# A change to a kernel

A Trainium2 kernel in raw Bass. Each change is traced through the code before it is run; then its result is given, and at the end why.

## The inputs

The reference program's inputs, by name, type and shape:

~~~text
x: float32 [4, 512, 128]
ctx_1024: float32 [4, 77, 128]
mask_BxSxS2_ff1: float32 [4, 512, 77]
mask_BxS2_bf0: bool [4, 77]
mask_BxS2_bf1: bool [4, 77]
g_xattn: float32 [4]
g_ffn: float32 [4]
L0_xattn_Wq: float32 [128, 128]
L0_xattn_bq: float32 [128]
L0_xattn_Wk: float32 [128, 128]
L0_xattn_bk: float32 [128]
L0_xattn_Wv: float32 [128, 128]
L0_xattn_bv: float32 [128]
L0_ffn_W_fc: float32 [512, 128]
L0_ffn_ln_w: float32 [512]
L0_ffn_ln_b: float32 [512]
L0_ffn_W_proj: float32 [128, 512]
L1_xattn_Wq: float32 [128, 128]
L1_xattn_bq: float32 [128]
L1_xattn_Wk: float32 [128, 128]
L1_xattn_bk: float32 [128]
L1_xattn_Wv: float32 [128, 128]
L1_xattn_bv: float32 [128]
L1_xattn_Wo: float32 [128, 128]
L1_xattn_bo: float32 [128]
L1_xattn_logit_scale: float32 [16]
L1_xattn_bias_table: float32 [257, 16]
L1_ffn_gate_w: float32 [128, 64]
L1_ffn_gate_b: float32 [64]
L1_ffn_w1: float32 [64, 128, 512]
L1_ffn_b1: float32 [64, 512]
L1_ffn_w2: float32 [64, 512, 128]
L1_ffn_b2: float32 [64, 128]
L2_xattn_ln_x_g: float32 [128]
L2_xattn_ln_x_b: float32 [128]
L2_xattn_ln_l_g: float32 [128]
L2_xattn_ln_l_b: float32 [128]
L2_xattn_qn_g: float32 [64]
L2_xattn_kn_g: float32 [64]
L2_xattn_Wq: float32 [128, 1024]
L2_xattn_Wkv: float32 [128, 2048]
L2_xattn_Wout: float32 [1024, 128]
L2_xattn_bout: float32 [128]
L2_ffn_router_w: float32 [128, 8]
L2_ffn_w1: float32 [8, 128, 352]
L2_ffn_v1: float32 [8, 128, 352]
L2_ffn_w2: float32 [8, 352, 128]
L2_ffn_bias: float32 [128]
L3_xattn_Wq: float32 [128, 128]
L3_xattn_Wk: float32 [128, 128]
L3_xattn_Wv: float32 [128, 128]
L3_xattn_Wo: float32 [128, 128]
L3_xattn_q_norm_w: float32 [8]
L3_xattn_k_norm_w: float32 [8]
L3_ffn_Wg: float32 [16, 128]
L3_ffn_We_gate: float32 [16, 64, 128]
L3_ffn_We_up: float32 [16, 64, 128]
L3_ffn_We_down: float32 [16, 128, 64]
L3_ffn_Ws_gate: float32 [256, 128]
L3_ffn_Ws_up: float32 [256, 128]
L3_ffn_Ws_down: float32 [128, 256]
L3_ffn_Wsg: float32 [1, 128]
~~~

## The kernel

This version passes the check below. Parts that the changes do not touch are left out, as marked.

~~~python
from contextlib import ExitStack, contextmanager
import concourse.bass as bass
import numpy as np
from concourse import mybir
F32 = mybir.dt.float32
BF16 = mybir.dt.bfloat16
I32 = mybir.dt.int32
U32 = mybir.dt.uint32
ALU = mybir.AluOpType
ACT = mybir.ActivationFunctionType
AX = mybir.AxisListType
B, S, D = 4, 512, 128
T = B * S
P = 128
TILES = T // P
QT = S // P
SK = 77
H, DH = 16, 8
QUAD, HQ = 4, 4
ROWS = HQ * SK
CH = 3
CR = -(-ROWS // CH)
NEG = -131072.0
LN_EPS = 1e-5
LOG_EXP = "natural_log_exp_and_others"
GELU = "gelu_and_others"
def rows_of(i):
    return min(CR, ROWS - i * CR)
# ... lines 29 to 32 left out
    def sem(self, name):
        if self.phases:
            self.phases[-1].append(self.nc.alloc_semaphore(name))
            return self.phases[-1][-1]
        return self.ctx.enter_context(self.nc.semaphore(name))
# ... lines 38 to 55 left out
    c.rowmask = c.keep("rowmask", [P, CH, 32])
# ... lines 57 to 91 left out
def layer_norm(c, name, pieces, loads=None, scratch=None, eps=LN_EPS):
# ... lines 93 to 95 left out
    with ExitStack() as ctx, c.phase():
# ... lines 97 to 103 left out
        with nc.Block() as block:
# ... lines 105 to 109 left out
            def _(pe):
                def variance(i):
                    w = pieces[i][2]
                    pe.wait_ge(squared, i + 1)
                    nc.tensor.matmul(var[:, i % 4, :w], c.mean[:, :], sq[:, i % 2, :w],
                                     start=True, stop=True).then_inc(var_ready, 1)
# ... lines 116 to 175 left out
def ternary_ffn(c, name, gate, weights, more_loads):
# ... lines 177 to 181 left out
    with ExitStack() as ctx, c.phase():
# ... lines 183 to 186 left out
        def sem(n):
            return c.sem(f"{name}_{n}")
# ... lines 189 to 210 left out
        with nc.Block() as block:
# ... lines 212 to 215 left out
            def _(pe):
                def up(n):
# ... lines 218 to 327 left out
            def _(dve):
                def normal(b):
                    dve.wait_ge(rstd_ready, b + 1)
                    nc.vector.tensor_tensor(c.xn[:, tokens(b)], CY[:, b, :], rstd[:, b % 2, :],
                                            ALU.mult).then_inc(normed, 1)
                def variance(b):
                    dve.wait_ge(mu_sq, b + 1)
                    nc.vector.scalar_tensor_tensor(out=v[:, b, :], in0=MM[:, 1, :], scalar=1.0 / NJ, in1=mu2[:, :],
                                                   op0=ALU.mult, op1=ALU.subtract).then_inc(var_made, 1)
# ... lines 337 to 426 left out
    def __init__(self, c, ctx, name, E, weight, bias=None):
        self.c, self.name, self.E, self.weight, self.bias = c, name, E, weight, bias
# ... lines 429 to 523 left out
def sorted_glu_moe(c, name, gate, more_loads):
# ... lines 525 to 529 left out
    with ExitStack() as whole, c.phase():
        def sem(n):
            return c.sem(f"{name}_{n}")
# ... lines 533 to 537 left out
        with ExitStack() as ctx:
# ... lines 539 to 541 left out
            bias = sb("bias", [P, 2])
# ... lines 543 to 552 left out
            with ExitStack() as own:
# ... lines 554 to 593 left out
                with nc.Block() as block:
# ... lines 595 to 607 left out
                    def _(pe):
                        def variance(b):
                            pe.wait_ge(squared, b + 1)
                            if b >= 2:
                                pe.wait_ge(logged, b - 1)
                            nc.tensor.matmul(VAR[:, b % 2, :], c.mean[:, :], sq[:, b % 2, :], start=True,
                                             stop=True).then_inc(var_ready, 1)
# ... lines 615 to 628 left out
                        def centre(b):
                            nc.tensor.matmul(CEN[:, b, :], c.center[:, :], c.xT[:, tokens(b)], start=True,
                                             stop=True).then_inc(centred, 1)
# ... lines 632 to 665 left out
                    def _(act):
# ... lines 667 to 671 left out
                        def scale(b):
# ... lines 673 to 675 left out
                            nc.scalar.activation(lnv[:, b % 2, :], VAR[:, b % 2, :], ACT.Ln,
                                                 bias=LN_EPS).then_inc(logged, 1)
# ... lines 678 to 706 left out
                    def _(dve):
                        def normal(b):
                            dve.wait_ge(rstd_ready, b + 1)
                            nc.vector.tensor_tensor(c.xn[:, tokens(b)], CEN[:, b, :], rstd[:, b % 2, :],
                                                    ALU.mult).then_inc(normed, 1)
# ... lines 712 to 870 left out
            with nc.Block() as block:
# ... lines 872 to 893 left out
                def _(pe):
# ... lines 895 to 899 left out
                    def up(n, at):
# ... lines 901 to 1011 left out
                def _(act):
                    def keep_rows(n):
                        act.wait_ge(rows_turned, n + 1)
                        if n >= 2:
                            act.wait_ge(v_ready, n - 1)
                        nc.scalar.copy(xsT[:, n % 2, :], XT[:, 0:P]).then_inc(xs_ready, 1)
                    def wide_part(n):
# ... lines 1019 to 1021 left out
                        nc.scalar.copy(hvT[:, n % 2, 0:2 * P], HT[:, 0, 0:2 * P]).then_inc(wide_kept, 1)
# ... lines 1023 to 1047 left out
        self.gate, self.up, self.down = (sb(n, [P, 10, P]) for n in ("Wg", "Wu", "Wd"))
# ... lines 1049 to 1058 left out
def shared_moe(c, name, gate, weights, out):
# ... lines 1060 to 1063 left out
    with ExitStack() as ctx, c.phase():
# ... lines 1065 to 1068 left out
        def sem(n):
            return c.sem(f"{name}_{n}")
# ... lines 1071 to 1084 left out
        wrows = nc.dram_tensor("weight_rows", [B - 1, E, S], F32, kind="Internal").ap()
# ... lines 1086 to 1107 left out
        with nc.Block() as block:
            @block.sync
            def _(sp):
                for b in range(1, B):
# ... lines 1112 to 1114 left out
                    rows = wrows[b - 1, :, :].rearrange("(u h) t -> h u t", h=2)
# ... lines 1116 to 1125 left out
            def _(pe):
                def variance(b):
                    pe.wait_ge(squared, b + 1)
                    if b >= 2:
                        pe.wait_ge(logged, b - 1)
                    nc.tensor.matmul(BP[:, b % 2, :], c.mean[:, :], sq[:, b % 2, :], start=True,
                                     stop=True).then_inc(var_ready, 1)
# ... lines 1133 to 1211 left out
            def _(act):
                def scale(b):
# ... lines 1214 to 1216 left out
                    nc.scalar.activation(lnv[:, b % 2, :], BP[:, b % 2, :], ACT.Ln, bias=LN_EPS).then_inc(logged, 1)
# ... lines 1218 to 1225 left out
                def keep_turned(b):
                    act.wait_ge(turned, b + 1)
                    nc.scalar.copy(wf[:, b - 1, :], Y[0:E, 1, :]).then_inc(kept, 1)
# ... lines 1229 to 1255 left out
            def _(dve):
                steps = 0
                def normal(b):
                    dve.wait_ge(rstd_ready, b + 1)
                    nc.vector.tensor_tensor(c.xn[:, tokens(b)], GU[:, b, :], rstd[:, b % 2, :],
                                            ALU.mult).then_inc(normed, 1)
# ... lines 1262 to 1404 left out
def capacity_moe(c, name, gate, ring):
# ... lines 1406 to 1409 left out
    with ExitStack() as whole, c.phase():
        def sem(n):
            return c.sem(f"{name}_{n}")
# ... lines 1413 to 1415 left out
        with ExitStack() as ctx:
# ... lines 1417 to 1428 left out
            with ExitStack() as own:
# ... lines 1430 to 1463 left out
                with nc.Block() as block:
# ... lines 1465 to 1475 left out
                    def _(pe):
                        def variance(b):
                            pe.wait_ge(squared, b + 1)
                            if b >= 2:
                                pe.wait_ge(logged, b - 1)
                            nc.tensor.matmul(VAR[:, b % 2, :], c.mean[:, :], sq[:, b % 2, :], start=True,
                                             stop=True).then_inc(var_ready, 1)
# ... lines 1483 to 1519 left out
                        def centre(b):
                            nc.tensor.matmul(CEN[:, b, :], c.center[:, :], c.xT[:, tokens(b)], start=True,
                                             stop=True).then_inc(centred, 1)
# ... lines 1523 to 1549 left out
                    def _(act):
# ... lines 1551 to 1555 left out
                        def scale(b):
# ... lines 1557 to 1559 left out
                            nc.scalar.activation(lnv[:, b % 2, :], VAR[:, b % 2, :], ACT.Ln,
                                                 bias=LN_EPS).then_inc(logged, 1)
# ... lines 1562 to 1591 left out
                    def _(dve):
                        def normal(b):
                            dve.wait_ge(rstd_ready, b + 1)
                            nc.vector.tensor_tensor(c.xn[:, tokens(b)], CEN[:, b, :], rstd[:, b % 2, :],
                                                    ALU.mult).then_inc(normed, 1)
# ... lines 1597 to 1746 left out
            with nc.Block() as block:
# ... lines 1748 to 1777 left out
                def _(pe):
# ... lines 1779 to 1784 left out
                    def up(n):
# ... lines 1786 to 1883 left out
                def _(act):
                    def keep_rows(n):
# ... lines 1886 to 1888 left out
                        nc.scalar.copy(xsT[:, n % 2, :], XT[:, n % 2, 0:P]).then_inc(xs_ready, 1)
# ... lines 1890 to 1909 left out
def latent_attention(c, name, gate):
    nc, d = c.nc, c.dram
    NP, HD, NK = 8, 64, 5
    R = B * NP
    with ExitStack() as ctx, c.phase():
# ... lines 1915 to 1918 left out
        def sem(n):
            return c.sem(f"{name}_{n}")
        cn = sb("cn", [P, B * SK])
        Wq, Wk, Wv = (sb(n, [P, NP * P]) for n in ("Wq", "Wk", "Wv"))
        Wo = sb("Wo", [P, NP, P])
        vec = sb("vec", [P, 8])
        cv = sb("cv", [P, 2])
# ... lines 1926 to 1947 left out
        TP, SP = ps("TP", [P, 2, S]), ps("SP", [P, 2, S])
# ... lines 1949 to 2013 left out
        with nc.Block() as block:
# ... lines 2015 to 2025 left out
            def _(pe):
                def centre(i):
                    src, _, w, _, _, bank, _ = PIECES[i]
                    if i == 2:
                        pe.wait_ge(ms_clipped, 3)
                    if i >= 3:
                        pe.wait_ge(n_normed, i)
                    nc.tensor.matmul(bank[:, 0:w], c.center[:, :], src, start=True, stop=True).then_inc(n_centred, 1)
                def variance(i):
                    w, bank = PIECES[i][2], PIECES[i][6]
                    pe.wait_ge(n_squared, i + 1)
                    if i >= 3:
                        pe.wait_ge(n_logged, i)
                    nc.tensor.matmul(bank[:, 0:w], c.mean[:, :], n_sq(i)[:, 0:w], start=True,
                                     stop=True).then_inc(n_var, 1)
                def project(g):
# ... lines 2042 to 2049 left out
                    nc.tensor.matmul(bank[:, 1, :], Wk[:, p * P:(p + 1) * P], c.xn[:, b * S:(b + 1) * S],
                                     start=True, stop=True).then_inc(k_ready, 1)
# ... lines 2052 to 2088 left out
                def first_values(i):
# ... lines 2090 to 2103 left out
                    mm.then_inc(v_ready, 1)
# ... lines 2105 to 2109 left out
                def maxima(g, u):
                    b, p = divmod(g, NP)
                    if u == 0:
                        pe.wait_ge(q_cast, g + 1)
                        pe.wait_ge(k_cast, g + 1)
                    if g * NK + u:
                        pe.wait_ge(s_used, g * NK + u)
                    else:
                        pe.wait_ge(c_clipped, 1)
                    if g == 1 and u == 0:
                        pe.wait_ge(negm_ready, 1)
                    if u == QT and g < NP:
                        pe.wait_ge(c_cast, p // 2 + 1)
                    if u < QT:
                        for h in range(2):
                            mm = nc.tensor.matmul(SP[:, h, :], qnb[half(h), g % 4, u * P:(u + 1) * P],
                                                  knb[half(h), g % 4, :], start=True, stop=True)
                    else:
                        for h in range(2):
                            nc.tensor.matmul(SP[:, h, 0:QT * SK].rearrange("q (t k) -> q t k", t=QT),
                                             c.onesb[half(h), :],
                                             negQ[half(h), b:b + 1, :].broadcast_to([HD, QT, SK]),
                                             start=True, stop=False, skip_group_check=True)
                        for t in range(QT):
                            for h in range(2):
                                mm = nc.tensor.matmul(SP[:, h, t * SK:(t + 1) * SK],
                                                      qnb[half(h), g % 4, t * P:(t + 1) * P],
                                                      kncb[half(h), p, b * SK:(b + 1) * SK],
                                                      start=False, stop=True, skip_group_check=True)
                    mm.then_inc(s_ready, 1)
# ... lines 2140 to 2145 left out
                def scores(r, k):
                    n, keys = width(k), keys_of(r, k)
# ... lines 2148 to 2179 left out
                def make_values(r):
# ... lines 2181 to 2183 left out
                    nc.tensor.matmul(QP[:, :], c.xn[:, b * S + j * P:b * S + (j + 1) * P],
                                     Wv[:, (g % 2) * S:(g % 2 + 1) * S], start=True, stop=True).then_inc(v_ready, 1)
# ... lines 2186 to 2289 left out
            def _(act):
                def square_x(i):
                    _, _, w, _, _, bank, _ = PIECES[i]
                    act.wait_ge(n_centred, i + 1)
                    if i >= 2:
                        act.wait_ge(n_var, i - 1)
                    nc.scalar.activation(n_sq(i)[:, 0:w], bank[:, 0:w], ACT.Square).then_inc(n_squared, 1)
# ... lines 2297 to 2311 left out
                def square_k(g):
                    act.wait_ge(k_ready, g + 1)
# ... lines 2314 to 2343 left out
                def keep_early(i):
                    act.wait_ge(v_ready, i + 1)
                    nc.scalar.copy(V[:, 0, i, :], MS[:, i, :]).then_inc(early_kept, 1)
                def keep_values(i):
                    act.wait_ge(v_ready, i + 1)
                    nc.scalar.copy(V[:, 0, i, :], KP[:, :]).then_inc(first_k, 1)
                def keep_later(i):
                    b, j = divmod(i, 2)
                    act.wait_ge(later_ready, i)
                    nc.scalar.copy(Vc[0:SK, b, j * S:(j + 1) * S], KP[0:SK, :]).then_inc(later_kept, 1)
                def exponentials(r, k):
                    n, b = width(k), r // NP
                    for h in range(2):
# ... lines 2357 to 2369 left out
                        nc.scalar.activation(prob[0:n, 2 * k + h, :], TP[0:n, h, :], ACT.Exp,
                                             bias=rowneg[0:n, b:b + 1] if k == 0 else 0.0).then_inc(p_ready, 1)
                def copy_values(r):
                    g, j = group(r), r % 4
                    act.wait_ge(v_ready, FIRST_V + r + 1)
                    nc.scalar.copy(V[:, g % 2, j, :], QP[:, :]).then_inc(v_copied, 1)
# ... lines 2376 to 2430 left out
            def _(dve):
# ... lines 2432 to 2451 left out
                def normal(i):
                    _, dst, w, _, at, bank, _ = PIECES[i]
                    dve.wait_ge(n_rooted, i + 1)
                    nc.vector.scalar_tensor_tensor(out=dst, in0=bank[:, 0:w], scalar=vec[:, at:at + 1],
                                                   in1=n_rs(i)[:, 0:w], op0=ALU.mult,
                                                   op1=ALU.mult).then_inc(n_normed, 1)
                    dve.wait_ge(n_normed, i + 1)
                    nc.vector.tensor_scalar(dst, dst, vec[:, at + 1:at + 2], None, ALU.add).then_inc(n_shifted, 1)
                def keep_raw(g):
# ... lines 2461 to 2466 left out
                    if g == 1:
                        dve.wait_ge(k_ready, 2)
# ... lines 2469 to 2481 left out
                def copy_first_values(i):
                    dve.wait_ge(v_ready, i + 1)
# ... lines 2484 to 2488 left out
                def reduce(g, u):
                    dve.wait_ge(s_ready, g * NK + u + 1)
                    if u < QT:
                        nc.vector.tensor_reduce(lat[:, g % 2, 2 * u:2 * u + 2], SP[:, :, :], AX.X, ALU.max,
                                                negate=True).then_inc(s_used, 1)
                    else:
                        nc.vector.tensor_reduce(con[:, g % 2, :].rearrange("q (t h) -> q h t", h=2),
                                                SP[:, :, 0:QT * SK].rearrange("q h (t k) -> q h t k", t=QT), AX.X,
                                                ALU.max, negate=True).then_inc(s_used, 1)
                def combine(g):
                    dve.wait_ge(s_used, g * NK + NK)
# ... lines 2500 to 2525 left out
                nc.vector.tensor_scalar(cv[:, 0:1], vec[:, 4:5], HD ** -0.5, None, ALU.mult).then_inc(prep, 1)
                nc.vector.tensor_tensor(cv[:, 1:2], vec[:, 6:7], c.gates[:, gate:gate + 1], ALU.mult).then_inc(prep, 1)
# ... lines 2528 to 2594 left out
            def _(pool):
                def cast_q(g):
                    pool.wait_ge(q_normed, g + 1)
                    nc.gpsimd.tensor_copy(qnb[:, g % 4, :], qn[:, g % 4, :]).then_inc(q_cast, 1)
# ... lines 2599 to 2649 left out
                nc.gpsimd.tensor_scalar(c.xT[:, :], c.xT[:, :], cv[:, 1:2], None, ALU.add).then_inc(prep, 1)
# ... lines 2651 to 2656 left out
class QuadTables:
    def __init__(self, c, ctx, name, wq, wk, wv, wo=None, mask=False, relbias=False, rope=False):
# ... lines 2659 to 2662 left out
        self.Wq, self.Wk, self.Wv = sb("Wq", [P, P]), sb("Wk", [P, P]), sb("Wv", [P, P])
# ... lines 2664 to 2670 left out
            self.maskT = sb("maskT", [P, B * CH, S])
# ... lines 2672 to 2685 left out
        self.k_in, self.loaded, self.tall_in = (c.sem(f"{name}_{n}") for n in ("k_in", "loaded", "tall_in"))
        self.bq_loaded = [c.sem(f"{name}_bq_loaded{i}") for i in range(3)] if relbias else []
    def load(self, sp):
        for dst, src in self.first:
            sp.dma_start(dst, src).then_inc(self.k_in, 16)
# ... lines 2691 to 2695 left out
    def load_tall(self, sp, dst, src):
        even = CR - CR % 16
        sp.dma_start(dst[0:even, :, :], src[0:even, :, :]).then_inc(self.tall_in, 16)
        sp.dma_start(dst[even:CR, :, :], src[even:CR, :, :]).then_inc(self.tall_in, 16)
# ... lines 2700 to 2706 left out
def quad_attention(c, name, gate, tables, bv=False, wo=False, mask=False, relbias=False, rope=False,
                   more_loads=None):
    nc, d = c.nc, c.dram
    with ExitStack() as ctx, c.phase():
# ... lines 2711 to 2714 left out
        def sem(n):
            return c.sem(f"{name}_{n}")
        adds = mask or relbias
        Wq, Wk, Wv, vec = tables.Wq, tables.Wk, tables.Wv, tables.vec
        k_in, loaded, tall_in, bq_loaded = tables.k_in, tables.loaded, tables.tall_in, tables.bq_loaded
        nfirst, nload = 16 * len(tables.first), 16 * len(tables.loads)
        cv = sb("cv", [P, 6])
        kT = sb("kT", [P, B * SK])
        vexp = sb("vexp", [P, B, CH * P])
        kexp = sb("kexp", [P, B, ROWS])
        kexpb = sb("kexpb", [P, B, ROWS], BF16)
        qT = sb("qT", [P, T])
        qb = sb("qb", [P, T], BF16)
# ... lines 2728 to 2730 left out
        lnd, rden, osb, on, up = (sb(n, [P, S]) for n in ("lnd", "rden", "osb", "on", "up"))
        if wo:
            Wo = tables.Wo
        if adds:
            added = sb("added", [P, QUAD, 512])
        if mask:
            maskT, maskQ = tables.maskT, tables.maskQ
            maskQb = sb("maskQb", [P, B * QT, SK], BF16)
        if relbias:
            tables.place_bias(ctx)
            biasT, biasQ, keym, rowm = tables.biasT, tables.biasQ, tables.keym, tables.rowm
            biasQb = sb("biasQb", [P, 3, QUAD * ROWS], BF16)
            negQ = sb("negQ", [P, B, SK], BF16)
            keep = sb("keep", [P, B * SK])
            rowkeep = sb("rowkeep", [P, B, 2 * CH])
# ... lines 2746 to 2753 stand in the diff
        turned = A[:, 0, 0:S // 2].bitcast(BF16)
        sq, lnv, rstd = prob[:, 0:2, :], prob[:, 2:4, :], prob[:, 4:6, :]
        (centred, squared, var_ready, logged, rstd_ready, normed) = (
            sem(n) for n in ("centred", "squared", "var_ready", "logged", "rstd_ready", "normed"))
        (k_ready, k_sq, k_ms, k_log, k_made, q_ready, q_sq, q_ms, q_log, q_rms, q_parts, q_added, q_made, q_cast,
         v_ready, v_made, consts, exp_scale, kb_made, masked, k_step, k_spread, tall_made) = (sem(n) for n in (
            "k_ready", "k_sq", "k_ms", "k_log", "k_made", "q_ready", "q_sq", "q_ms", "q_log", "q_rms", "q_parts",
            "q_added", "q_made", "q_cast", "v_ready", "v_made", "consts", "exp_scale", "kb_made", "masked", "k_step",
            "k_spread", "tall_made"))
        (s_ready, s_used, nm_turned, negm_ready, t_ready, t_added, p_ready, pv_done, den_log, den_ready, o_copied,
         o_normed, y_ready, up_ready, x_updated) = (sem(n) for n in (
            "s_ready", "s_used", "nm_turned", "negm_ready", "t_ready", "t_added", "p_ready", "pv_done", "den_log",
            "den_ready", "o_copied", "o_normed", "y_ready", "up_ready", "x_updated"))
# ... lines 2767 to 2772 stand in the diff
        with nc.Block() as block:
            if more_loads:
                @block.sync
                def _(sp):
# ... lines 2777 to 2782 left out
            def _(pe):
                def maxima(b, u):
                    t, half = u // 2, u % 2
                    bank = OD if b == 0 and half else A
                    if u == 0:
                        pe.wait_ge(q_cast, b + 1)
                        pe.wait_ge(kb_made, 1)
                    if b == 0 and u == 0 and rope:
                        pe.wait_ge(q_parts, 8)
                    if b == 0 and u == 1:
                        pe.wait_ge(logged, B)
                        if rope:
                            pe.wait_ge(q_log, B)
# ... lines 2796 to 2802 stand in the diff
                        pe.wait_ge(negm_ready, b)
                    for j in range(2):
                        g = 2 * half + j
                        out = bank[:, j, 0:ROWS]
                        if mask:
# ... lines 2808 to 2822 left out
                    mm.then_inc(s_ready, 1)
                def turn(b):
                    pe.wait_ge(s_used, (b + 1) * NU)
# ... lines 2826 to 2828 left out
                def scores(n):
                    b, i = divmod(n, CH)
                    r = rows_of(i)
                    if n:
                        pe.wait_ge(t_added if adds else p_ready, 2 * n)
                    for g in range(QUAD):
                        nc.tensor.matmul(TP[0:r, g, :], kexp[quarter(g), b, i * CR:i * CR + r],
                                         qT[quarter(g), b * S:(b + 1) * S], start=True, stop=False)
                    if i == 0:
                        pe.wait_ge(negm_ready, b + 1)
                    for g in range(QUAD):
                        nc.tensor.matmul(TP[0:r, g, :], c.sel[quarter(g), i * CR:i * CR + r],
                                         negm[quarter(g), b % 2, :], start=False, stop=True).then_inc(t_ready, 1)
                def values(n):
                    b, i = divmod(n, CH)
                    r = rows_of(i)
# ... lines 2845 to 2851 stand in the diff
                                         prob[0:r, 4 * (n % 2) + g, :], start=i == 0, stop=i == CH - 1)
                def sums(n):
                    b, i = divmod(n, CH)
                    r = rows_of(i)
                    if i == 0 and b:
                        pe.wait_ge(up_ready if wo else den_log, b)
                    for g in range(QUAD):
                        mm = nc.tensor.matmul(DEN[quarter(g), :], c.rowmask[0:r, i, :],
                                              prob[0:r, 4 * (n % 2) + g, :], start=i == 0, stop=i == CH - 1)
# ... lines 2861 to 2865 left out
                ctxall = c.ctxrep[:, :, 0:SK]
                def centre(b):
                    nc.tensor.matmul(TP[:, b, :], c.center[:, :], c.xT[:, b * S:(b + 1) * S], start=True,
                                     stop=True).then_inc(centred, 1)
                def variance(b):
                    pe.wait_ge(squared, b + 1)
                    if b >= 2:
                        pe.wait_ge(logged, b - 1)
                    nc.tensor.matmul(OD[:, b % 2, :], c.mean[:, :], sq[:, b % 2, :], start=True,
                                     stop=True).then_inc(var_ready, 1)
                def queries(b):
                    tokens = c.xn[:, b * S:(b + 1) * S]
                    pe.wait_ge(normed, b + 1)
                    nc.tensor.matmul(TP[:, b, :], Wq[:, :], tokens, start=True, stop=True).then_inc(q_ready, 1)
                def turned_queries(b):
# ... lines 2881 to 2884 left out
                    nc.tensor.matmul(A[:, b % 2, :], Wqp[:, :], c.xn[:, b * S:(b + 1) * S], start=True,
# ... lines 2886 to 2893 left out
                                     stop=True).then_inc(q_ms, 1)
                def own_values(b):
                    if rope:
# ... lines 2897 to 2903 stand in the diff
                                              start=True, stop=True)
# ... lines 2905 to 2926 stand in the diff
                    turned_queries(0)
                    variance(3)
                    squares(0)
                    queries(1)
                    turned_queries(1)
                    queries(2)
                    turned_queries(2)
                    own_values(0)
                    queries(3)
                    squares(1)
                    turned_queries(3)
                    own_values(1)
                    squares(2)
# ... lines 2940 to 2964 stand in the diff
                    scores(n)
                    if units:
                        maxima(b + 1, units[0])
                    if n:
                        values(n - 1)
                    if wo and i == 1 and b:
                        output(b - 1)
                    if units:
                        maxima(b + 1, units[1])
# ... lines 2974 to 2984 left out
            def _(act):
                def exponential(n, j):
# ... lines 2987 to 2990 left out
                    else:
                        act.wait_ge(t_ready, QUAD * n + 2 * j + 2)
# ... lines 2993 to 2997 left out
                def denominators(b):
                    act.wait_ge(pv_done, CH * b + CH)
# ... lines 3000 to 3004 left out
                    if b < B - 1:
                        nc.scalar.copy(osb[:, :], O[:, :]).then_inc(o_copied, 1)
                def raise_by(b):
                    act.wait_ge(y_ready if wo else o_normed, b + 1)
                    if b:
                        act.wait_ge(x_updated, b)
                    nc.scalar.activation(up[:, :], DEN[:, :] if wo else on[:, :], ACT.Identity, bias=cv[:, 2:3],
                                         scale=c.gates[:, gate:gate + 1]).then_inc(up_ready, 1)
                def square_x(b):
                    act.wait_ge(centred, b + 1)
                    if b >= 2:
                        act.wait_ge(var_ready, b - 1)
                    nc.scalar.activation(sq[:, b % 2, :], TP[:, b, :], ACT.Square).then_inc(squared, 1)
                def scale_x(b):
                    act.wait_ge(var_ready, b + 1)
                    if b >= 2:
                        act.wait_ge(normed, b - 1)
                    nc.scalar.activation(lnv[:, b % 2, :], OD[:, b % 2, :], ACT.Ln, bias=LN_EPS).then_inc(logged, 1)
# ... lines 3023 to 3030 stand in the diff
                act.wait_ge(k_ready, 1)
                if rope:
                    def square(b):
# ... lines 3034 to 3036 left out
                        nc.scalar.activation(rsq[:, b % 2, :], TP[:, b, :], ACT.Square).then_inc(q_sq, 1)
                    def rms(b):
                        act.wait_ge(q_ms, b + 1)
                        nc.scalar.activation(rln[:, b % 2, :], OD[:, b % 2, :], ACT.Ln,
                                             bias=DH * 1e-6).then_inc(q_log, 1)
                        act.wait_ge(q_log, b + 1)
# ... lines 3043 to 3053 stand in the diff
                    nc.scalar.activation(rden[:, 0:KV], TP[:, 3, 0:KV], ACT.Ln, bias=1e-6,
                                         scale=1.0 / DH).then_inc(k_log, 1)
                    scale_x(0)
                    act.wait_ge(k_log, 1)
                    nc.scalar.activation(osb[:, 0:KV], rden[:, 0:KV], ACT.Exp, scale=-0.5).then_inc(k_log, 1)
                    square_x(2)
                    scale_x(1)
                    square_x(3)
# ... lines 3062 to 3070 left out
                    hold(2)
                    rms(3)
                    hold(3)
                else:
                    nc.scalar.activation(kT[:, :], A[:, 0, 0:KV], ACT.Identity, bias=vec[:, 1:2]).then_inc(k_made, 1)
                    def own_queries(b):
# ... lines 3077 to 3085 stand in the diff
                    square_x(3)
                    act.wait_ge(consts, 3)
                    own_queries(0)
                    scale_x(2)
# ... lines 3090 to 3095 stand in the diff
                for n in range(N):
                    b, i = divmod(n, CH)
                    exponential(n, 0)
                    if i == 1 and b:
# ... lines 3100 to 3102 left out
                        denominators(b - 1)
                denominators(B - 1)
                raise_by(B - 1)
            @block.vector
# ... lines 3107 to 3113 stand in the diff
                        nm[:, t, 64 * half:64 * half + 64].rearrange("p (a x) -> p a x", a=2)[:, :, 0:HQ],
                        (OD if b == 0 and half else A)[:, :, 0:ROWS].rearrange("p a (h k) -> p a h k", h=HQ),
                        AX.X, ALU.max, negate=True).then_inc(s_used, 1)
                def shift(b):
                    dve.wait_ge(nm_turned, b + 1)
                    nc.vector.tensor_copy(negm[:, b % 2, :], turned).then_inc(negm_ready, 1)
                def add(n, j):
                    if not adds:
                        return
                    b, i = divmod(n, CH)
                    r, g = rows_of(i), 2 * j
                    dve.wait_ge(t_ready, QUAD * n + g + 2)
# ... lines 3126 to 3137 left out
                def normal(b):
                    dve.wait_ge(rstd_ready, b + 1)
                    nc.vector.tensor_tensor(c.xn[:, b * S:(b + 1) * S], TP[:, b, :], rstd[:, b % 2, :],
                                            ALU.mult).then_inc(normed, 1)
                dve.wait_ge(k_in, nfirst)
                nc.vector.memset(nm[:, :, :], 0.0).then_inc(consts, 1)
                if relbias:
                    dve.wait_ge(exp_scale, 1)
                    nc.vector.tensor_scalar(cv[:, 0:1], cv[:, 3:4], 4.0, DH ** -0.5, ALU.min,
                                            ALU.mult).then_inc(consts, 1)
                else:
                    nc.vector.memset(cv[:, 0:1], DH ** -0.5).then_inc(consts, 1)
                dve.wait_ge(consts, 2)
                nc.vector.tensor_tensor(cv[:, 1:2], vec[:, 0:1], cv[:, 0:1], ALU.mult).then_inc(consts, 1)
                if relbias:
                    rows = rowm[0:CR, :].rearrange("p (b i) -> p b i", b=B)
                    nc.vector.tensor_scalar(negQ[:, :, :], keym[:, :].rearrange("p (b k) -> p b k", b=B), NEG / 32,
                                            None, ALU.mult).then_inc(masked, 1)
                    nc.vector.tensor_scalar(rowkeep[0:CR, :, 0:CH], rows, -1.0, 1.0, ALU.mult,
                                            ALU.add).then_inc(masked, 1)
                    nc.vector.tensor_scalar(rowkeep[0:CR, :, CH:], rows, NEG, None, ALU.mult).then_inc(masked, 1)
# ... lines 3159 to 3163 left out
                elif rope:
                    dve.wait_ge(k_ready, 2)
# ... lines 3166 to 3173 left out
                    normal(0)
                    dve.wait_ge(k_step, 1)
                    dve.wait_ge(k_log, 2)
                    nc.vector.tensor_tensor(kT[:, :], prob[:, 6, 0:KV], osb[:, 0:KV], ALU.mult).then_inc(k_step, 1)
                else:
                    dve.wait_ge(k_made, 1)
                def spread_keys():
                    if rope:
                        dve.wait_ge(k_step, 2)
                    nc.vector.tensor_tensor(
                        kexp[:, :, :].rearrange("p b (h k) -> p b h k", h=HQ),
# ... lines 3185 to 3190 stand in the diff
                    i = b % 2
                    own = qT[:, b * S:(b + 1) * S]
                    dve.wait_ge(q_ready, (2, 4, 6, 8)[b])
                    dve.wait_ge(q_sq, b + 1)
                    nc.vector.scalar_tensor_tensor(out=own, in0=TP[:, b, :], scalar=vec[:, 6:7],
# ... lines 3196 to 3198 left out
                    nc.vector.scalar_tensor_tensor(out=rb[:, i, :], in0=A[:, i, :], scalar=vec[:, 7:8],
                                                   in1=qcs[:, 1, :], op0=ALU.mult, op1=ALU.mult).then_inc(q_parts, 1)
                def first_queries():
                    dve.wait_ge(q_parts, 2)
                    nc.vector.tensor_tensor(qT[:, 0:S], qT[:, 0:S], rb[:, 0, :], ALU.add).then_inc(q_added, 1)
                    dve.wait_ge(q_added, 1)
                    dve.wait_ge(q_rms, 1)
                    nc.vector.tensor_tensor(qT[:, 0:S], qT[:, 0:S], rr[:, 0, :], ALU.mult).then_inc(q_made, 1)
                    dve.wait_ge(q_made, 1)
                    nc.vector.tensor_copy(qb[:, 0:S], qT[:, 0:S]).then_inc(q_cast, 1)
                if not rope:
                    spread_keys()
                def spread_values(b):
                    dve.wait_ge(v_ready, b + 1)
                    for i, j in ((0, 2), (2, 3)):
                        r, n = rows_of(i), j - i
                        nc.vector.tensor_tensor(
                            vexp[0:r, b, i * P:j * P].rearrange("p (i g e) -> p i g e", i=n, g=QUAD),
# ... lines 3217 to 3224 stand in the diff
                    nc.vector.tensor_scalar(maskQb[:, :, :], maskQ[:, :, :], 1e4, -1e4, ALU.mult,
                                            ALU.add).then_inc(masked, 1)
                normal(2)
# ... lines 3228 to 3233 stand in the diff
                    parts(1)
                    parts(2)
# ... lines 3236 to 3243 stand in the diff
                                            ALU.add).then_inc(tall_made, 1)
# ... lines 3245 to 3257 stand in the diff
                                        c.gates[:, gate:gate + 1], ALU.mult).then_inc(consts, 1)
                shift(0)
                if relbias:
                    dve.wait_ge(tall_in, 32)
                for n in range(N):
                    b, i = divmod(n, CH)
                    units = UNITS[i] if b + 1 < B else ()
                    if mask and i == 0:
                        dve.wait_ge(tall_made, b + 1)
# ... lines 3267 to 3272 left out
                    if units and i == CH - 1:
# ... lines 3274 to 3278 left out
                nc.vector.tensor_tensor(c.xT[:, T - S:], c.xT[:, T - S:], up[:, :], ALU.add).then_inc(x_updated, 1)
                dve.wait_ge(x_updated, B)
            @block.gpsimd
            def _(pool):
                if relbias:
# ... lines 3284 to 3296 stand in the diff
                        nc.gpsimd.tensor_tensor(own, own, rb[:, b % 2, :], ALU.add).then_inc(q_added, 1)
                        pool.wait_ge(q_added, b + 1)
                        pool.wait_ge(q_rms, b + 1)
# ... lines 3300 to 3314 stand in the diff
                    nc.gpsimd.tensor_tensor(on[:, :], osb[:, :], rden[:, :], ALU.mult).then_inc(o_normed, 1)
                    pool.wait_ge(up_ready, b + 1)
                    tokens = c.xT[:, b * S:(b + 1) * S]
                    nc.gpsimd.tensor_tensor(tokens, tokens, up[:, :], ALU.add).then_inc(x_updated, 1)
def flamingo_kernel(nc, dram, out):
    with ExitStack() as ctx:
        c = Core(nc, ctx, dram)
        place_shared(c)
        with ExitStack() as until_moe:
            ring = ExpertRing(c, until_moe)
            ternary = TernaryWeights(c, until_moe)
            with ExitStack() as until_first:
                masked = QuadTables(c, until_first, "a0", "L0_Wq", "L0_Wk", "L0_Wv", mask=True)
# ... lines 3328 to 3341 left out
def shape_constants():
# ... lines 3343 to 3356 left out
    def rope(n, theta):
# ... lines 3358 to 3372 left out
def layout(i):
# ... lines 3374 to 3415 left out
    bias = a["L1_xattn_bias_table"][rel].transpose(2, 1, 0)
# ... lines 3417 to 3468 left out
~~~

## The check

Each version is built for the chip and then run in the instruction-level simulator with its race detector on. The run must end, and the outputs must be finite and agree with the reference within bounds. A version can fail by a data race, a semaphore race, a deadlock, NaN or inf, wrong values, a read of memory that it has not written, or a refusal by the build. The simulator fills memory that was never written with NaN and refuses most reads of bytes that still belong to an earlier tile.

## Change 1, to the kernel above

~~~diff
--- before.py
+++ after.py
@@ -2746,8 +2746,8 @@
         if rope:
             Wqp, Wkp, blk8, qcs, kcs = tables.Wqp, tables.Wkp, tables.blk8, tables.qcs, tables.kcs
             rsq, rln, rr, rb = (sb(n, [P, 2, S]) for n in ("rsq", "rln", "rr", "rb"))
-            v_kept, v_spread = sem("v_kept"), sem("v_spread")
-            held = (osb, up)
+        v_kept, v_spread = sem("v_kept"), sem("v_spread")
+        held = (osb, up)
         bq_cast = sem("bq_cast")
         TP, A, OD = ps("TP", [P, QUAD, 512]), ps("A", [P, 2, 512]), ps("OD", [P, 2, 512])
         O, DEN = OD[:, 0, :], OD[:, 1, :]
@@ -2767,6 +2767,7 @@
         NU = 2 * QT
         N = B * CH
         UNITS = ((0, 1, 2), (3, 4, 5), (6, 7))
+        FIRST = tuple(range(NU)) if rope else (0, 2, 1, 3, 4, 5, 6, 7)
         KV = B * SK
         def quarter(g):
             return slice(32 * g, 32 * g + 32)
@@ -2796,7 +2797,7 @@
                     if b == 0 and half == 0 and relbias and t < 3:
                         pe.wait_ge(bq_cast, t + 1)
                     if b == 0 and u >= 2:
-                        pe.wait_ge(s_used, u - 1)
+                        pe.wait_ge(s_used, FIRST.index(u - 2) + 1)
                     if b:
                         pe.wait_ge(s_used, b * NU + u)
                     if u == 0 and b:
@@ -2845,7 +2846,7 @@
                     if i == 0 and b:
                         pe.wait_ge(o_copied, b)
                     pe.wait_ge(p_ready, 2 * (n + 1))
-                    if rope and n == 0:
+                    if n == 0:
                         pe.wait_ge(v_spread, 4)
                     for g in range(QUAD):
                         nc.tensor.matmul(O[quarter(g), :], vexp[0:r, b, i * P + 32 * g:i * P + 32 * g + 32],
@@ -2897,7 +2898,7 @@
                         pe.wait_ge(q_parts, 2 * b + 1)
                         pe.wait_ge(q_sq, b + 1)
                     else:
-                        pe.wait_ge(q_cast, b + 1)
+                        pe.wait_ge(q_made, b + 1)
                     for i in range(CH):
                         mm = nc.tensor.matmul(TP[0:rows_of(i), b, i * P:(i + 1) * P],
                                               c.ctxrep[:, b, i * CR:i * CR + rows_of(i)], Wv[:, :],
@@ -2905,22 +2906,20 @@
                     if wo and bv and b == B - 1:
                         mm = nc.tensor.matmul(TP[:, b, 511:512], Wo[:, :], vec[:, 2:3], start=True, stop=True)
                     mm.then_inc(v_ready, 1)
-                for b in range(B - 1):
-                    centre(b)
-                pe.wait_ge(k_in, nfirst)
-                nc.tensor.matmul(A[:, 0, 0:KV], Wk[:, :], ctxall, start=True, stop=True).then_inc(k_ready, 1)
+                def keys():
+                    pe.wait_ge(k_in, nfirst)
+                    nc.tensor.matmul(A[:, 0, 0:KV], Wk[:, :], ctxall, start=True, stop=True).then_inc(k_ready, 1)
                 if rope:
+                    for b in range(B - 1):
+                        centre(b)
+                    keys()
                     nc.tensor.matmul(A[:, 1, 0:KV], Wkp[:, :], ctxall, start=True, stop=True).then_inc(k_ready, 1)
                     pe.wait_ge(k_sq, 1)
                     nc.tensor.matmul(TP[:, 3, 0:KV], blk8[:, :], lnd[:, 0:KV], start=True, stop=True).then_inc(k_ms, 1)
                     variance(0)
                     pe.wait_ge(k_log, 1)
                     centre(3)
-                else:
-                    centre(3)
-                    variance(0)
-                variance(1)
-                if rope:
+                    variance(1)
                     variance(2)
                     pe.wait_ge(loaded, nload)
                     queries(0)
@@ -2940,25 +2939,40 @@
                     own_values(2)
                     squares(3)
                     own_values(3)
+                    for u in FIRST:
+                        maxima(0, u)
                 else:
+                    centre(0)
+                    centre(1)
+                    keys()
+                    variance(0)
+                    centre(2)
+                    variance(1)
+                    centre(3)
                     pe.wait_ge(loaded, nload)
                     queries(0)
                     variance(2)
                     queries(1)
                     variance(3)
+                    pe.wait_ge(masked, 1)
+                    maxima(0, FIRST[0])
                     queries(2)
+                    maxima(0, FIRST[1])
+                    queries(3)
                     own_values(0)
-                    queries(3)
-                if adds:
-                    pe.wait_ge(masked, 1)
-                for u in range(NU):
-                    maxima(0, u)
-                    if not rope and u in (2, 4, 6):
-                        own_values(u // 2)
+                    maxima(0, FIRST[2])
+                    own_values(1)
+                    maxima(0, FIRST[3])
+                    own_values(2)
+                    maxima(0, FIRST[4])
+                    own_values(3)
+                    for u in FIRST[5:]:
+                        maxima(0, u)
                 turn(0)
-                pe.wait_ge(v_made, 4 if rope else 2 * B)
-                if rope:
-                    pe.wait_ge(v_kept, 4)
+                pe.wait_ge(v_made, 4)
+                pe.wait_ge(v_kept, 4)
+                if wo and bv:
+                    pe.wait_ge(consts, 4)
                 for n in range(N):
                     b, i = divmod(n, CH)
                     units = UNITS[i] if b + 1 < B else ()
@@ -3023,8 +3037,15 @@
                     act.wait_ge(logged, b + 1)
                     nc.scalar.activation(rstd[:, b % 2, :], lnv[:, b % 2, :], ACT.Exp, scale=-0.5)\
                         .then_inc(rstd_ready, 1)
+                def hold(b):
+                    act.wait_ge(v_ready, b + 1)
+                    for i, j in ((0, 2), (2, 3)):
+                        nc.scalar.copy(held[b - 2][0:rows_of(i), i * P:j * P],
+                                       TP[0:rows_of(i), b, i * P:j * P]).then_inc(v_kept, 1)
                 nc.scalar.preload_act_table_set(LOG_EXP)
                 square_x(0)
+                if not rope:
+                    square_x(1)
                 act.wait_ge(k_in, nfirst)
                 if relbias:
                     nc.scalar.activation(cv[:, 3:4], vec[:, 4:5], ACT.Exp).then_inc(exp_scale, 1)
@@ -3043,11 +3064,6 @@
                         if b >= 2:
                             act.wait_ge(q_made, b - 1)
                         nc.scalar.activation(rr[:, b % 2, :], rln[:, b % 2, :], ACT.Exp, scale=-0.5).then_inc(q_rms, 1)
-                    def hold(b):
-                        act.wait_ge(v_ready, b + 1)
-                        for i, j in ((0, 2), (2, 3)):
-                            nc.scalar.copy(held[b - 2][0:rows_of(i), i * P:j * P],
-                                           TP[0:rows_of(i), b, i * P:j * P]).then_inc(v_kept, 1)
                     nc.scalar.activation(lnd[:, 0:KV], A[:, 0, 0:KV], ACT.Square).then_inc(k_sq, 1)
                     square_x(1)
                     act.wait_ge(k_ms, 1)
@@ -3077,9 +3093,6 @@
                         act.wait_ge(q_ready, b + 1)
                         nc.scalar.activation(qT[:, b * S:(b + 1) * S], TP[:, b, :], ACT.Identity, bias=cv[:, 1:2],
                                              scale=cv[:, 0:1]).then_inc(q_made, 1)
-                        nc.scalar.activation(qb[:, b * S:(b + 1) * S], TP[:, b, :], ACT.Identity, bias=cv[:, 1:2],
-                                             scale=cv[:, 0:1]).then_inc(q_cast, 1)
-                    square_x(1)
                     scale_x(0)
                     square_x(2)
                     scale_x(1)
@@ -3090,6 +3103,8 @@
                     scale_x(3)
                     for b in range(1, B):
                         own_queries(b)
+                    hold(2)
+                    hold(3)
                 act.wait_ge(consts, 5 if wo and bv else 4)
                 if relbias:
                     act.wait_ge(masked, 3)
@@ -3107,7 +3122,7 @@
             def _(dve):
                 def reduce(b, u):
                     t, half = u // 2, u % 2
-                    dve.wait_ge(s_ready, b * NU + u + 1)
+                    dve.wait_ge(s_ready, b * NU + u + 1 if b else FIRST.index(u) + 1)
                     if b and u == 0:
                         dve.wait_ge(nm_turned, b)
                     nc.vector.tensor_reduce(
@@ -3185,6 +3200,8 @@
                         kT[:, :].rearrange("p (b a k) -> p b a k", b=B, a=1).broadcast_to([P, B, HQ, SK]),
                         c.quadmask[:, :].rearrange("p (b h k) -> p b h k", b=1, k=1).broadcast_to([P, B, HQ, SK]),
                         ALU.mult).then_inc(k_spread, 1)
+                    if not rope:
+                        normal(0)
                     dve.wait_ge(k_spread, 1)
                     nc.vector.tensor_copy(kexpb[:, :, :], kexp[:, :, :]).then_inc(kb_made, 1)
                 def parts(b):
@@ -3217,8 +3234,6 @@
                             TP[0:r, b, i * P:j * P].rearrange("p (i g e) -> p i g e", i=n, g=QUAD),
                             c.rowmask[0:r, i:j, :].rearrange("p i (g e) -> p i g e", g=1)
                             .broadcast_to([r, n, QUAD, 32]), ALU.mult).then_inc(v_made, 1)
-                if not rope:
-                    normal(0)
                 normal(1)
                 if mask:
                     dve.wait_ge(loaded, nload)
@@ -3228,6 +3243,8 @@
                 if rope:
                     dve.wait_ge(loaded, nload)
                     parts(0)
+                else:
+                    reduce(0, FIRST[0])
                 normal(3)
                 if rope:
                     first_queries()
@@ -3236,8 +3253,8 @@
                     spread_keys()
                     parts(3)
                     spread_values(0)
-                reduce(0, 0)
-                reduce(0, 1)
+                    reduce(0, FIRST[0])
+                reduce(0, FIRST[1])
                 if mask:
                     dve.wait_ge(tall_in, 32)
                     nc.vector.tensor_scalar(maskT[0:CR, 0:CH, :], maskT[0:CR, 0:CH, :], 1e4, -1e4, ALU.mult,
@@ -3245,13 +3262,14 @@
                 for b in range(B):
                     if wo and bv and b == B - 1:
                         dve.wait_ge(v_ready, B)
+                        dve.wait_ge(v_kept, 4)
                         nc.vector.tensor_tensor(cv[:, 4:5], TP[:, b, 511:512], vec[:, 3:4],
                                                 ALU.add).then_inc(consts, 1)
-                    if b == 1 or not rope:
+                    if b == 1 or b == 0 and not rope:
                         spread_values(b)
                     if b < 3:
-                        reduce(0, 2 * b + 2)
-                        reduce(0, 2 * b + 3)
+                        reduce(0, FIRST[2 * b + 2])
+                        reduce(0, FIRST[2 * b + 3])
                 if wo and bv:
                     dve.wait_ge(consts, 4)
                 nc.vector.tensor_tensor(cv[:, 2:3], cv[:, 4:5] if wo and bv else vec[:, 3:4] if wo else vec[:, 2:3],
@@ -3284,13 +3302,11 @@
                     for i in range(3):
                         pool.wait_ge(bq_loaded[i], 16)
                         nc.gpsimd.tensor_copy(biasQb[:, i:i + 1, :], biasQ[:, i:i + 1, :]).then_inc(bq_cast, 1)
-                if mask:
-                    pool.wait_ge(tall_in, 32)
-                    for b in range(1, B):
-                        pool.wait_ge(tall_made, b)
-                        rows = maskT[0:CR, b * CH:(b + 1) * CH, :]
-                        nc.gpsimd.tensor_scalar(rows, rows, 1e4, -1e4, ALU.mult, ALU.add).then_inc(tall_made, 1)
-                if rope:
+                if not rope:
+                    for b in range(B):
+                        pool.wait_ge(q_made, b + 1)
+                        nc.gpsimd.tensor_copy(qb[:, b * S:(b + 1) * S], qT[:, b * S:(b + 1) * S]).then_inc(q_cast, 1)
+                else:
                     for b in range(1, B):
                         own = qT[:, b * S:(b + 1) * S]
                         pool.wait_ge(q_parts, 2 * b + 2)
@@ -3300,15 +3316,21 @@
                         nc.gpsimd.tensor_tensor(own, own, rr[:, b % 2, :], ALU.mult).then_inc(q_made, 1)
                         pool.wait_ge(q_made, b + 1)
                         nc.gpsimd.tensor_copy(qb[:, b * S:(b + 1) * S], own).then_inc(q_cast, 1)
-                    for b in (2, 3):
-                        pool.wait_ge(v_kept, 2 * b - 2)
-                        for i, j in ((0, 2), (2, 3)):
-                            r, n = rows_of(i), j - i
-                            nc.gpsimd.tensor_tensor(
-                                vexp[0:r, b, i * P:j * P].rearrange("p (i g e) -> p i g e", i=n, g=QUAD),
-                                held[b - 2][0:r, i * P:j * P].rearrange("p (i g e) -> p i g e", i=n, g=QUAD),
-                                c.rowmask[0:r, i:j, :].rearrange("p i (g e) -> p i g e", g=1)
-                                .broadcast_to([r, n, QUAD, 32]), ALU.mult).then_inc(v_spread, 1)
+                for b in (2, 3):
+                    pool.wait_ge(v_kept, 2 * b - 2)
+                    for i, j in ((0, 2), (2, 3)):
+                        r, n = rows_of(i), j - i
+                        nc.gpsimd.tensor_tensor(
+                            vexp[0:r, b, i * P:j * P].rearrange("p (i g e) -> p i g e", i=n, g=QUAD),
+                            held[b - 2][0:r, i * P:j * P].rearrange("p (i g e) -> p i g e", i=n, g=QUAD),
+                            c.rowmask[0:r, i:j, :].rearrange("p i (g e) -> p i g e", g=1)
+                            .broadcast_to([r, n, QUAD, 32]), ALU.mult).then_inc(v_spread, 1)
+                if mask:
+                    pool.wait_ge(tall_in, 32)
+                    for b in range(1, B):
+                        pool.wait_ge(tall_made, b)
+                        rows = maskT[0:CR, b * CH:(b + 1) * CH, :]
+                        nc.gpsimd.tensor_scalar(rows, rows, 1e4, -1e4, ALU.mult, ALU.add).then_inc(tall_made, 1)
                 for b in range(B - 1):
                     pool.wait_ge(den_ready, b + 1)
                     pool.wait_ge(o_copied, b + 1)
~~~

### Trace

1. Hunks in order.
- H1: `v_kept`, `v_spread`, `held = (osb, up)` now exist for all variants.
- H2: `FIRST` = 0..7 with rope, else (0,2,1,3,4,5,6,7).
- H3: the b=0 `s_used` wait in `maxima` becomes `FIRST.index(u - 2) + 1`.
- H4: `values(0)` always waits `v_spread` 4.
- H5: non-rope `own_values` waits `q_made` instead of `q_cast`.
- H6, H7: PE prologue split; new non-rope order of centre, `keys`, variance (TP, A, OD).
- H7: non-rope maxima interleaved with queries and `own_values`; unconditional `masked` 1; then `v_made` 4, `v_kept` 4, `consts` 4.
- H8, H9: `hold` shared; `square_x(1)` moves early.
- H10, H11: ACT stops writing `qb`; non-rope `hold(2)`, `hold(3)`.
- H12: `reduce` waits `s_ready` by `FIRST`.
- H13 to H16: `normal(0)` moves into `spread_keys`; first reduces move.
- H17: `v_kept` 4 before the read of `TP[:, 3, 511:512]`; DVE spreads only b=0,1.
- H18, H19: Pool casts `qb`, spreads b=2,3, then scales `maskT`.

2. Rope path. `FIRST.index(u-2)+1 = u-1` and `FIRST.index(u)+1 = u+1`. The PE, ACT, DVE and Pool orders reassemble to the old ones. The dropped `if adds` wait matters only for rope with `adds`; the callers are left out.

3. `masked` 1 is unconditional for non-rope. The printed increments sit under `if mask` and `if relbias`. The `QuadTables` call at line 3327 has `mask=True`; the calls of `quad_attention` are left out, and no printed line shows a non-rope call without either.

4. Banks A and OD in the first maxima. Issue order, bank, `s_ready`: u=0 A 1; u=2 A 2; u=1 OD 3; u=3 OD 4; u=4 A 5; u=5 OD 6; u=6 A 7; u=7 OD 8. DVE reduces in the same order, so `s_used` counts alike. Waits: u=2 needs index(0)+1=1, the reduce of u=0 on A. u=3 needs index(1)+1=3 (u=1, OD). u=4 needs index(2)+1=2 (u=2, A). u=5 needs 4 (u=3), u=6 needs 5 (u=4), u=7 needs 6 (u=5). Every wait names the previous reader of its bank. u=1 keeps `logged` B, covering the last Ln read of OD. u=0 overwrites the keys in A after `kb_made` 1, which follows `k_spread`, which follows `k_made`.

5. Can the non-rope prologue cycle? PE: centre 0, 1, keys, variance(0), centre 2, variance(1), centre 3, queries(0), variance(2), queries(1), variance(3). ACT: square 0, 1, kT, scale 0, square 2, scale 1, square 3, own_queries(0), scale 2, scale 3. `square_x(2)` needs `centred` 3 and `var_ready` 1; `square_x(3)` needs 4 and 2; PE supplies these before `queries(0)`. `scale_x(2)` needs `normed` 1, `scale_x(3)` needs `normed` 2 and `var_ready` 4. DVE: kexp, normal(0), kexpb, normal(1), maskQb, normal(2), reduce(0,0), normal(3), reduce(0,2). `maxima(0,0)` needs `masked` 1, `q_cast` 1, `kb_made` 1; Pool gives `q_cast` 1 after `q_made` 1, behind only the `bq_loaded` copies. `normal(3)` follows `reduce(0,0)`, and PE issued `maxima(0,0)` before `queries(3)`. No edge points backwards.

6. Later PE waits. `own_values(0)` needs `q_made` 1. DVE `spread_values(0)` needs `v_ready` 1, then reduces u=1, 3; `spread_values(1)` needs `v_ready` 2, issued before `maxima(0,3)`; then reduces u=4, 5. `maxima(0,3)` needs `s_used` 3, reachable after `own_values(0)` and `maxima(0,1)`. `own_values(3)` needs `q_made` 4, from ACT's loop, which needs `q_ready` 4, already issued. At b=3 DVE waits `v_ready` 4 and `v_kept` 4; `hold(2)`, `hold(3)` need only `v_ready` 3, 4. PE's `v_made` 4 is two spreads of two; `consts` 4 is three earlier increments plus `cv[:, 4:5]`. All counts are met.

7. TP banks. `own_values(b)` overwrites bank b, whose readers are now `square_x(b)`, `normal(b)` (before `queries(b)` by `normed`) and the single ACT activation that increments `q_made`. With the `qb` activation gone, `q_made` b+1 is the last reader. Bank 3: ACT `hold(3)` and the DVE read of column 511 would collide, since the Trainium skill, PSUM — Partial Sum Buffer, counts reads by two engines on one bank and quadrant as a collision; `dve.wait_ge(v_kept, 4)` separates them. `scores(0)` writes banks 0 to 3 after `v_made` 4 (banks 0, 1), `v_kept` 4 (banks 2, 3) and `consts` 4 (column 511). DVE reads banks 0, 1 while ACT reads 2, 3; DVE's read of bank 0 follows `v_ready` 1, hence `q_made` 1.

8. Pool cast. Operands `qb` (bf16) and `qT` (fp32) are SBUF, legal for GpSimd, the same form as the rope cast. Reads follow `q_made` b+1; `maxima(b,0)` waits `q_cast` b+1. `qT` is only read afterwards in the printed lines.

9. `held` lifetime. `hold` writes `osb[0:103, 0:256]` and `osb[0:102, 256:384]` (CR=103, rows_of(2)=102); Pool reads exactly these ranges after `v_kept` 2, and `up` after 4. The next writers are `denominators(0)`, after `pv_done` 3, and `raise_by(0)`, after `y_ready` or `o_normed`. `pv_done` comes from matmuls behind `values(0)`, which waits `v_spread` 4, the completion of Pool's reads. That wait also orders `vexp[:, 2:4]` before `values` reads it. With `wo`, `y_ready` comes from `output(0)`, issued at n=4, also behind `values(0)`. `vexp` rows for b=0,1 come from DVE under `v_made` 4, so all four batches are written.

10. Pool reorder of `maskT`. Pool waits `tall_made` 1 from DVE, issued after `reduce(0,2)`; its increments give 2, 3, 4, each ordered behind the previous by its own wait. DVE waits `tall_made` b+1 at n=0, 3, 6, 9. Pool's earlier work needs `v_kept` 4, which does not depend on DVE's main loop; ACT's holds come before `act.wait_ge(consts, ...)`. `v_spread` 4 precedes the mask work, so `values(0)` is not held by it.

11. ACT and DVE neighbours. `square_x(1)` before `k_in` writes `sq[:, 1]` after `centred` 2 and needs no table data. `normal(0)` between kexp and the `k_spread` wait touches `xn`, TP bank 0 and `rstd` only, and reads bank 0 after `rstd_ready` 1, behind `square_x(0)` through `squared` and `var_ready`. For relbias, `maxima(0,2)` has t=1 and waits `bq_cast` 2; u=1 has t=0, covered by u=0's wait. `negQ` is the first `masked` increment, with the wait value unchanged. Two more semaphores per non-rope phase; no memory growth.

12. Weighing. No race, cycle or miscount follows from the printed lines. The riskiest new access is `maxima(0,4)` rewriting A after the permuted reduce, closed by `pe.wait_ge(s_used, FIRST.index(u - 2) + 1)` = 2; next is bank 3 of TP, closed by `dve.wait_ge(v_kept, 4)`. The open items are the unseen callers in step 3 and the unseen `maxima` body. The forecast is a pass.

Verdict before the run: it passes the check (chance of passing: 82 in 100).

### Result

The version passed the check. It also gave the right result on a Trainium2 chip.

## Why change 1 passed

A near version failed with a data race:

~~~text
PsumBankConflict: PSUM bank conflict (core 0): DVE READ(a1_TP) and the earlier Activation READ(a1_TP) both use PSUM bank 3, partitions 0-31, and nothing orders them: the earlier instruction is Activation instruction #121 and engine DVE is only synchronized with Activation instructions through #117.
Prior Instruction I-2019 : ACT TensorCopy out=[dt.float32@a1_up_set+256:[[512, 102], [1, 128]]] in=[dt.float32@a1_TP_set+1792:[[2048, 102], [1, 128]]]  update:S[a1_v_kept]++1
[cut]
~~~

From that version to this one:

~~~diff
--- before.py
+++ after.py
@@ -3263,4 +3263,5 @@
                     if wo and bv and b == B - 1:
                         dve.wait_ge(v_ready, B)
+                        dve.wait_ge(v_kept, 4)
                         nc.vector.tensor_tensor(cv[:, 4:5], TP[:, b, 511:512], vec[:, 3:4],
                                                 ALU.add).then_inc(consts, 1)
~~~

The change gives bank 3 of `TP` a new reader in the non-rope path: ACT's `hold(3)` copies `TP[0:rows_of(i), 3, i * P:j * P]` into `up`. With `wo and bv`, DVE also reads `TP[:, b, 511:512]` at b=3. Both wait only on `v_ready` 4, so they can run together.

The rule comes from the Trainium skill, PSUM — Partial Sum Buffer: two engines on one bank and quadrant collide, read against read included, even at disjoint columns, and colliding readers mostly get wrong data. The message agrees with it.

In the near version, I-2019 reads offset 1792 = 3·512 + 256 over 102 partitions and 128 columns. It writes `a1_up` at 256 and increments `v_kept`: the second copy of `hold(3)`. The DVE instruction is cut from the message; it is likely the column 511 read, the one the diff guards.

`dve.wait_ge(v_kept, 4)` closes the pair: `hold(2)` gives 1 and 2, `hold(3)` gives 3 and 4, so DVE starts after the last copy completes. It cannot cycle, since the holds wait only on `v_ready`.

In the original kernel the column 511 read needed no such wait, because the non-rope path had no `hold` and DVE itself spread bank 3 through `spread_values(3)`.

The trace in hindsight. Step 7 decided it: it named the pair of `hold(3)` and the column 511 read, and the wait on `v_kept` 4. Step 12 ranked it second, behind the bank A wait, whose removal was not run.

Step 11 holds: `held` reuses `osb` and `up`, so memory does not grow, and `square_x(1)` reads nothing that `k_in` guards, while `preload_act_table_set(LOG_EXP)` still precedes it.

The result settles step 3's doubt: no non-rope call hangs on `masked` 1. Steps 2, 3 and 9 rested on left-out lines: the callers, the increments of `pv_done` and `y_ready`. Step 4's link from `kb_made` to `k_made` under relbias also passes through left-out lines.

To carry over. When a change moves the evacuation of a PSUM bank from one engine to another, list every remaining reader of that bank, single-column reads included. Check that each on another engine and in the same quadrant is ordered against the new reader, as by a wait for the full count of the new reader's semaphore, and not only after the matmul.
